# A change to a kernel

A Trainium2 kernel in raw Bass. Each change is traced through the code before it is run; then its result is given, and at the end why.

## The inputs

From the reference program:

~~~python
kernel_name = 'mk_conv_preact_d1_conv_nchw256_61aab5'
_drawn_inputs = setup_inputs
def setup_inputs(seed: int = 0):
    np.random.seed(seed)
    _w = jnp.asarray
    def _rec_inputs():
        import jax
        import jax.numpy as jnp
        _gk = jax.random.key(seed)
        x = -0.0002928 + 1 * jax.random.normal(jax.random.fold_in(_gk, 1), (4, 256, 64, 64), jnp.float32)
        return x
    x = _rec_inputs()
    def _L0_conv_setup():
        import jax, jax.numpy as jnp
        import numpy as np
        B, C, H, W = (4, 256, 64, 64)
        CQ = C // 4
        key = jax.random.key(seed)
        k1, k2, k3, k4, k5 = jax.random.split(key, 5)
        x = jax.random.normal(k1, (B, C, H, W), dtype=jnp.float32)
        Wq = jax.random.normal(k2, (CQ, C), dtype=jnp.float32) * (1.0 / np.sqrt(C))
        Wk = jax.random.normal(k3, (CQ, C), dtype=jnp.float32) * (1.0 / np.sqrt(C))
        Wv = jax.random.normal(k4, (C, C), dtype=jnp.float32) * (1.0 / np.sqrt(C))
        gamma = jax.random.normal(k5, (1,), dtype=jnp.float32)
        return {'x': x, 'Wq': Wq, 'Wk': Wk, 'Wv': Wv, 'gamma': gamma}
    _L0_conv_all = _L0_conv_setup()
    _L0_conv_in = {k: v for k, v in _L0_conv_all.items() if k in ('Wq', 'Wk', 'Wv', 'gamma', )}
    del _L0_conv_all
    return {
        "x": x,
        "L0_conv_Wq": _L0_conv_in["Wq"],
        "L0_conv_Wk": _L0_conv_in["Wk"],
        "L0_conv_Wv": _L0_conv_in["Wv"],
        "L0_conv_gamma": _L0_conv_in["gamma"],
    }
def setup_inputs(seed=0):
    import zlib
    import numpy as np
    out = dict(_drawn_inputs(seed))
    spreads = {}
    factors = {}
    for name, (base, spread) in spreads.items():
        noise = np.random.default_rng([zlib.crc32(name.encode()), seed]).standard_normal(out[name].shape)
        drawn = base * np.exp(spread * noise) if base else spread * noise
        out[name] = jnp.asarray(drawn.astype(out[name].dtype))
    for name, factor in factors.items():
        out[name] = (out[name] * factor).astype(out[name].dtype)
    return out
~~~

## The kernel

This version passes the check below. Parts that the changes do not touch are left out, as marked.

~~~python
import concourse.bass as bass
from concourse import mybir
from contextlib import ExitStack
def groupnorm_attention(nc, x, wqT, wkT, wvT, gamma, out):
    f32, f16, i32 = mybir.dt.float32, mybir.dt.float16, mybir.dt.int32
    ALU, ACT, AX = mybir.AluOpType, mybir.ActivationFunctionType, mybir.AxisListType
    BATCH, C, N = x.shape
    P = 128
    H = C // P
    CQ = wqT.shape[1]
    M = 256
    CPB = N // M
    K = BATCH * CPB
    T = N // P
    GT = 4
    G = T // GT
    GW = GT * M
    MB2 = M // P
    RING = 4
    FGW = 512
# ... lines 21 to 28 stand in the diff
    NQ = P // QP
    NB = M // QP
    CONSTS = 3 + 1 + 2 * NQ - 1
    EPS = 1e-5
    SHIFT = 8.0
    RSQRT_GUESS = 0x5F3759DF
    COEF = 22
    COEF_VAR = 10
# ... lines 37 to 51 stand in the diff
        def sb(name, shape, dt):
            return ctx.enter_context(nc.sbuf_tensor(name, shape, dt))
# ... lines 54 to 74 stand in the diff
        OT = sb("OT", [P, H, MB2, NQ, QP], f32)
        ATT = sb("ATT", [P, H, MB2, NQ, QP], f32)
# ... lines 77 to 84 stand in the diff
        alike = sb("alike", [P, P], f32)
        rden = sb("rden", [P, MB2], f32)
        stats = sb("stats", [P, H, NPC * 2, 6], f32)
        mv = sb("mv", [P, H, 2], f32)
        cm = sb("cm", [P, 32], f32)
        cv = sb("cv", [P, 32], f32)
        tm = sb("tm", [P, NG, GN], f32)
        tv = sb("tv", [P, NG, GN], f32)
        gmean = sb("gmean", [P, NG], f32)
        gvar = sb("gvar", [P, NG], f32)
        gr = sb("gr", [P, NG], f32)
        gt = sb("gt", [P, NG], f32)
        bm = sb("bm", [P, NG, GN], f32)
        br = sb("br", [P, NG, GN], f32)
        nmean = sb("nmean", [P, 32], f32)
# ... lines 100 to 108 stand in the diff
        x0_in = [sem(f"x0_in{i}") for i in range(NPC)]
        xin_in = sem("xin_in")
        xres_in = sem("xres_in")
        out_stored = [sem("out_stored0"), sem("out_stored1")]
        consts = sem("consts")
        places = sem("places")
        w_split = sem("w_split")
        w_hi = sem("w_hi")
        xin_read = sem("xin_read")
        x0_measured = sem("x0_measured")
        coef_step = sem("coef_step")
        coefs_ready = sem("coefs_ready")
        res_coefs = sem("res_coefs")
        xn_ready = sem("xn_ready")
        xh_ready = sem("xh_ready")
        xl_ready = [sem("xl_ready0"), sem("xl_ready1")]
# ... lines 125 to 136 stand in the diff
        mx_shared = sem("mx_shared")
        mxc_ready = sem("mxc_ready")
        mb_ready = sem("mb_ready")
        sub_ready = sem("sub_ready")
        exp_done = sem("exp_done")
        pl_ready = sem("pl_ready")
        weighed = sem("weighed")
        rden_ready = sem("rden_ready")
        osb_ready = sem("osb_ready")
        ot_ready = sem("ot_ready")
        osb_turned = sem("osb_turned")
        att_in = [sem(f"att_in{i}") for i in range(NQ)]
        res_ready = sem("res_ready")
        out_ready = sem("out_ready")
        last_ready = sem("last_ready")
        block = ctx.enter_context(nc.Block())
        def sc(s):
            k, g = divmod(s, G)
            first = (k % 2) * T * M + g * GW
# ... lines 156 to 172 stand in the diff
            for q in range(NPC):
# ... lines 174 to 179 stand in the diff
                b, j = divmod(k, CPB)
                sp.dma_start(xres[:, :, :], xv[b, :, :, j * M:(j + 1) * M]).then_inc(xres_in, 16)
            def store(k):
                b, j = divmod(k, CPB)
                if k == K - 1:
                    sp.wait_ge(last_ready, 1)
                else:
                    sp.wait_ge(out_ready, k + 1)
                sp.dma_start(ov[b, :, :, j * M:(j + 1) * M], RES[:, k % 2, :, :]).then_inc(out_stored[k % 2], 16)
            def regroup(k):
                sp.wait_ge(osb_turned, k + 1)
                if k > 0:
                    sp.wait_ge(out_ready, k)
                for q in range(NQ):
                    for i in range(NQ):
                        sp.dma_start(ATT[q * QP:(q + 1) * QP, :, :, i, :],
# ... lines 196 to 202 stand in the diff
                    regroup(k - 1)
                    store(k - 1)
                if k + 1 < K:
                    sp.wait_ge(res_ready, k + 1)
                    residual_input(k + 1)
                if b + 1 < BATCH:
                    p = j - STAT_FIRST + 1
                    if 0 <= p < NPC:
                        if p > 0:
                            sp.wait_ge(xin_read, b * NPC + p)
                        elif b > 0:
                            sp.wait_ge(xl_ready[1], NPC * (b + 1))
                            sp.wait_ge(xl_ready[0], NPC * (b + 1))
                        load(b + 1, p)
                    p = j - NORM_FIRST + 1
                    if j == STAT_FIRST + NPC - 1:
                        sp.wait_ge(xin_read, (b + 1) * NPC)
                        load(b + 1, 0)
# ... lines 221 to 226 stand in the diff
        @block.gpsimd
        def _(pool):
            pool.memset(V[:, :].rearrange("p (t w) -> p t w", w=VW)[:, :, C:C + 1], 1.0).then_inc(consts, 1)
            pool.memset(ident[:, :], 0.0).then_inc(consts, 1)
            pool.wait_ge(consts, 2)
            pool.affine_select(out=ident[:, :], in_=ident[:, :], compare_op=ALU.not_equal, fill=1.0,
                               base=0, pattern=[[-1, P]], channel_multiplier=1).then_inc(consts, 1)
            pool.memset(alike[:, :], 0.0).then_inc(consts, 1)
            for i, shift in enumerate(range(QP - P, P, QP)):
                pool.wait_ge(consts, 4 + i)
                pool.affine_select(out=alike[:, :], in_=alike[:, :], compare_op=ALU.not_equal, fill=1.0,
                                   base=shift, pattern=[[-1, P]], channel_multiplier=1).then_inc(consts, 1)
            for q in range(NPC):
                pool.wait_ge(xh_ready, 2 * q + 2)
                pool.tensor_tensor(XL[:, 1, piece(q)], x0[:, 1, piece(q)], XH[:, 1, piece(q)],
                                   ALU.subtract).then_inc(xl_ready[1], 1)
            def low_weights(s):
                pool.wait_ge(exp_done, s + 1)
                pool.tensor_tensor(PL[:, s % RING, :], sc(s), PH[:, s % RING, :], ALU.subtract).then_inc(pl_ready, 1)
            def residual(k):
                b = k // CPB
# ... lines 248 to 251 left out
                for h in range(H):
                    r = pool.tensor_scalar(RES[:, k % 2, h, :], xres[:, h, :], rscale[:, b % 2, h:h + 1],
                                           rbias[:, b % 2, h:h + 1], ALU.mult, ALU.add)
                r.then_inc(res_ready, 1)
            def add_attention(k):
                for q in range(NQ):
                    pool.wait_ge(att_in[q], 16 * NQ * (k + 1))
                pool.wait_ge(res_ready, k + 1)
                flat = "p h m q n -> p (h m q n)"
                r = RES[:, k % 2, :, :].rearrange("p h n -> p (h n)")
                pool.tensor_tensor(r, r, ATT[:, :, :, :, :].rearrange(flat), ALU.add).then_inc(out_ready, 1)
            def low_input(b, p):
                for h in range(H):
                    pool.wait_ge(xh_ready, 2 * (NPC * b + p) + h + 1)
                    pool.tensor_tensor(XL[:, h, piece(p)], xin[:, h, :], XH[:, h, piece(p)],
                                       ALU.subtract).then_inc(xl_ready[h], 1)
            for s in range(EXP_LEAD):
                low_weights(s)
            for n in range(K * G):
                k, g = divmod(n, G)
                b, j = divmod(k, CPB)
                if n + EXP_LEAD < K * G:
                    low_weights(n + EXP_LEAD)
                if g == 4:
                    residual(k)
                if g == 5 and k > 0:
                    add_attention(k - 1)
                if g == 6 and b + 1 < BATCH and NORM_FIRST <= j < NORM_FIRST + NPC:
                    low_input(b + 1, j - NORM_FIRST)
        @block.tensor
        def _(pe):
            mm = nc.tensor.matmul
            def project_fg(u, o):
                b, i = divmod(u, NFG)
# ... lines 286 to 301 stand in the diff
                        mm(o, xh, wvl[:, h, :], start=False, stop=False)
                        m = mm(o, xl, wvh[:, h, :], start=False, stop=h == H - 1)
                m.then_inc(v_ready, 1)
# ... lines 305 to 405 stand in the diff
                    act.wait_ge(weighed, s - RING + 1)
# ... lines 407 to 455 stand in the diff
                    for h in range(H):
                        nc.scalar.copy(XH[:, h, piece(p)], xin[:, h, :]).then_inc(xh_ready, 1)
        @block.vector
        def _(dve):
            ve = nc.vector
            def stepper(n, before):
                done = [before]
                def step(ins):
                    done[0] += 1
                    ins.then_inc(coef_step, 1)
                    dve.wait_ge(coef_step, n * COEF + done[0])
                return step, done
            def group_variances(n):
# ... lines 469 to 477 left out
                step(ve.tensor_reduce(gmean[:, :], tm[:, :, :], axis=AX.X, op=ALU.add))
# ... lines 479 to 481 left out
                step(ve.tensor_tensor(tm[:, :, :], tm[:, :, :], spread, ALU.subtract))
                step(ve.tensor_tensor(tm[:, :, :], tm[:, :, :], tm[:, :, :], ALU.mult))
                step(ve.tensor_tensor(tv[:, :, :], tv[:, :, :], tm[:, :, :], ALU.add))
                step(ve.tensor_reduce(gvar[:, :], tv[:, :, :], axis=AX.X, op=ALU.add))
                step(ve.tensor_scalar(gvar[:, :], gvar[:, :], 1.0 / GN, EPS, ALU.mult, ALU.add))
                assert done[0] == COEF_VAR
            def inverse_roots(n):
# ... lines 489 to 492 left out
                step(ve.tensor_scalar(gr[:, :].bitcast(i32), gt[:, :].bitcast(i32), -1.0, float(RSQRT_GUESS),
                                      ALU.mult, ALU.add))
                for _ in range(3):
                    step(ve.scalar_tensor_tensor(gt[:, :], gr[:, :], -0.5, gr[:, :], ALU.mult, ALU.mult))
                    step(ve.tensor_tensor(gt[:, :], gt[:, :], gvar[:, :], ALU.mult))
                    step(ve.scalar_tensor_tensor(gr[:, :], gt[:, :], 1.5, gr[:, :], ALU.add, ALU.mult))
                ve.transpose(nmean[:, :], bm[:, :, :].rearrange(flat))
                step(ve.tensor_copy(br[:, :, :], gr[:, :].unsqueeze(2).to_broadcast([P, NG, GN])))
                assert done[0] == COEF
                ve.transpose(nrstd[:, :], br[:, :, :].rearrange(flat)).then_inc(coefs_ready, 1)
                dve.wait_ge(coefs_ready, n + 1)
                ve.tensor_scalar(rscale[:, n % 2, :], nrstd[:, 0:H], 1.0, None, ALU.add)
                ve.scalar_tensor_tensor(rbias[:, n % 2, :], nmean[:, 0:H], -1.0, nrstd[:, 0:H],
# ... lines 506 to 532 stand in the diff
                    dve.wait_ge(places, 2)
                else:
# ... lines 535 to 545 stand in the diff
                if c > 0:
                    dve.wait_ge(sub_ready, c * G)
                ve.transpose(MB[:, 0:M], mxc[:, :].unsqueeze(2).to_broadcast([P, NB, QP])).then_inc(mb_ready, 1)
# ... lines 549 to 578 stand in the diff
                if k > 0:
                    for q in range(NQ):
                        dve.wait_ge(att_in[q], 16 * NQ * k)
                ve.transpose(OT[:, :, :, :, :].rearrange("p h m q n -> p h m (q n)"),
                             OSB[:, :, :].rearrange("p m (h c) -> p h m c", h=H)).then_inc(osb_turned, 1)
# ... lines 584 to 590 stand in the diff
            for i in range(NQ):
                last = ve.memset(place[i * QP:(i + 1) * QP, i, :], 1.0)
            last.then_inc(places, 1)
            ve.memset(cm[:, :], 0.0)
            ve.memset(cv[:, :], 1.0)
            for q in range(NPC):
                dve.wait_ge(x0_in[q], 16)
                for a in range(2 * q, 2 * q + 2):
                    for h in range(H):
                        last = ve.bn_stats(stats[:, h, a, :], x0[:, h, a * 512:(a + 1) * 512])
            last.then_inc(x0_measured, 1)
            dve.wait_ge(x0_measured, 1)
            group_variances(0)
            inverse_roots(0)
            for q in range(NPC + 1):
                if q < NPC:
                    for h in range(H):
                        last = normalise(x0[:, h, piece(q)], h)
                    last.then_inc(xn_ready, 1)
                if q > 0:
                    dve.wait_ge(xh_ready, 2 * q)
                    ve.tensor_tensor(XL[:, 0, piece(q - 1)], x0[:, 0, piece(q - 1)], XH[:, 0, piece(q - 1)],
                                     ALU.subtract).then_inc(xl_ready[0], 1)
                if q == 0:
# ... lines 615 to 666 stand in the diff
                        dve.wait_ge(xin_in, 16 * (2 * NPC * b + p + 1))
                        for a in range(2):
                            for h in range(H):
                                last = ve.bn_stats(stats[:, h, 2 * p + a, :], xin[:, h, a * 512:(a + 1) * 512])
                        last.then_inc(xin_read, 1)
                    if j == VARS_AT:
                        dve.wait_ge(xin_read, (b + 1) * NPC)
                        group_variances(b + 1)
                    if j == ROOTS_AT:
                        inverse_roots(b + 1)
                    if NORM_FIRST <= j < NORM_FIRST + NPC:
                        p = j - NORM_FIRST
                        dve.wait_ge(xin_in, 16 * (2 * NPC * b + NPC + p + 1))
# ... lines 680 to 682 left out
            divide(K - 1)
            scale_output(K - 1)
            add_residual(K - 1)
def kernel(**inputs):
# ... lines 687 to 692 left out
    arrays = {
        "x": x.reshape(b, c, hh * ww),
        "wqT": np.ascontiguousarray(np.transpose(inputs["L0_conv_Wq"])),
# ... lines 696 to 700 left out
    args = [nc.dram_tensor(n, a.shape, f32, kind="ExternalInput").ap() for n, a in arrays.items()]
# ... lines 702 to 705 left out
~~~

## The check

Each version is built for the chip and then run in the instruction-level simulator with its race detector on. The run must end, and the outputs must be finite and agree with the reference within bounds. A version can fail by a data race, a semaphore race, a deadlock, NaN or inf, wrong values, a read of memory that it has not written, or a refusal by the build. The simulator fills memory that was never written with NaN and refuses most reads of bytes that still belong to an earlier tile. The race detector takes semaphore waits and drains, with what follows from them, as order. Queue order serves between TensorE's matmuls and transposes, except in the row-tile case below; on another engine it does not order a compute instruction's write after an earlier compute instruction's read, whatever the distance. It also counts as data races, when nothing orders them, two engines on one PSUM bank and 32-partition quadrant, reads included; two matmuls from different row tiles of one tiling mode into one bank and quadrant; and two Pool instructions in which different Q7 cores both read or both write the same 16 partitions, the cores being counted from each operand's start partition. A wait on an engine's compute instruction covers its earlier compute instructions. Most reads of SBUF or PSUM bytes last written under another tensor's name are refused, padding included.

## Change 1, to the kernel above

~~~diff
--- before.py
+++ after.py
@@ -21,8 +21,8 @@
     NFG = N // FGW
     NPC = 4
     PC = N // NPC
-    VW = C + 2 + C
-    VL0 = C + 2
+    VW = 528
+    VL0 = 264
     GN = 8
     NG = 32 // GN
     QP = 32
@@ -37,15 +37,21 @@
     SUB_LEAD = 4
     EXP_LEAD = 3
     FG_FIRST = CPB - 3
-    V_FIRST = CPB - 1
+    OB = 3
     STAT_FIRST = 1
     VARS_AT = 5
     ROOTS_AT = 6
     NORM_FIRST = 7
     assert 2 * CQ == P and C == H * P and G == NFG == 8 and MB2 == 2 and CPB == 16
-    FG_AT = {(FG_FIRST, 3 + i): i for i in range(5)} | {(FG_FIRST + 1, 3 + i): 5 + i for i in range(3)}
-    V_AT = {(V_FIRST, 3 + i): i for i in range(4)}
-    V_LATE = {(0, 3 + i): 4 + i for i in range(4)}
+    MID, END = 0, 1
+    FG_AT = {place: i for i, place in enumerate(
+        [(FG_FIRST, g, END) for g in (0, 1, 3, 4, 5, 6)] + [(FG_FIRST + 1, g, END) for g in (0, 1)])}
+    V_AT = {place: i for i, place in enumerate(
+        [(CPB - 1, 0, END)] + [(CPB - 1, g, e) for g in (1, 3, 4, 5, 6) for e in (MID, END)])}
+    V_LATE = {place: len(V_AT) + i for i, place in enumerate(
+        [(0, 0, END), (0, 1, MID), (0, 1, END), (0, 3, MID), (0, 3, END)])}
+    NV = 2 * G
+    assert len(FG_AT) == NFG and len(V_AT) + len(V_LATE) == NV
     xv = x.rearrange("b (h p) n -> b p h n", p=P)
     ov = out.rearrange("b (h p) n -> b p h n", p=P)
     with ExitStack() as ctx:
@@ -54,21 +60,21 @@
         def sem(name):
             return ctx.enter_context(nc.semaphore(name))
         F1 = sb("F1", [P, N], f16)
-        G1 = sb("G1", [P, N], f16)
-        GL = sb("GL", [P, N], f16)
+        GG = sb("GG", [P, 2, N], f16)
+        G1, GL = GG[:, 0, :], GG[:, 1, :]
         V = sb("V", [P, T * VW], f16)
         XH = sb("XH", [P, H, N], f16)
         XL = sb("XL", [P, H, N], f16)
-        wqk = sb("wqk", [P, H, P], f32)
-        wv = sb("wv", [P, H, C], f32)
-        wqkh = sb("wqkh", [P, H, P], f16)
-        wqkl = sb("wqkl", [P, H, P], f16)
+        wqkh = sb("wqkh", [P, H, P + CQ], f16)
+        wqkl = sb("wqkl", [P, H, P + CQ], f16)
         wvh = sb("wvh", [P, H, C], f16)
         wvl = sb("wvl", [P, H, C], f16)
         gam = sb("gam", [P, 1], f32)
         ident = sb("ident", [P, P], f32)
         SC = sb("SC", [P, 2 * T * M], f32)
         x0 = SC[:, T * M:2 * T * M].rearrange("p (h n) -> p h n", h=H)
+        wqk = SC[:, 0:H * (P + CQ)].rearrange("p (h q) -> p h q", h=H)
+        wv = SC[:, H * (P + CQ):H * (P + CQ + C)].rearrange("p (h v) -> p h v", h=H)
         PH = sb("PH", [P, RING, GW], f16)
         PL = sb("PL", [P, RING, GW], f16)
         OSB = sb("OSB", [P, MB2, C], f32)
@@ -77,8 +83,9 @@
         RES = sb("RES", [P, 2, H, M], f32)
         xin = sb("xin", [P, H, PC], f32)
         xres = sb("xres", [P, H, M], f32)
-        MX = sb("MX", [P, 2 * M], f32)
-        MT = sb("MT", [P, 2 * M], f32)
+        XM = sb("XM", [P, GW], f32)
+        MX = sb("MX", [P, M], f32)
+        MT = sb("MT", [P, M], f32)
         mxs = sb("mxs", [P, NQ, NB], f32)
         mxc = sb("mxc", [P, NB], f32)
         place = sb("place", [P, NQ, NB], f32)
@@ -100,9 +107,8 @@
         nrstd = sb("nrstd", [P, 32], f32)
         rscale = sb("rscale", [P, 2, H], f32)
         rbias = sb("rbias", [P, 2, H], f32)
-        O = ctx.enter_context(nc.psum_tensor("O", [P, 2, MB2, 512], f32))
-        S = ctx.enter_context(nc.psum_tensor("S", [P, GW], f32))
-        XM = ctx.enter_context(nc.psum_tensor("XM", [P, 512], f32))
+        O = ctx.enter_context(nc.psum_tensor("O", [P, OB, 512], f32))
+        S = ctx.enter_context(nc.psum_tensor("S", [P, 2, GW], f32))
         MB = ctx.enter_context(nc.psum_tensor("MB", [P, 512], f32))
         mxq = MB[:, M:M + NB]
         w_in = sem("w_in")
@@ -125,12 +131,14 @@
         fg_ready = sem("fg_ready")
         fg_hi = sem("fg_hi")
         fg_done = sem("fg_done")
+        g_in = [sem(f"g_in{i}") for i in range(NFG)]
         v_ready = sem("v_ready")
         v_hi = sem("v_hi")
         v_done = sem("v_done")
         s_ready = sem("s_ready")
         s_stored = sem("s_stored")
         s_maxed = sem("s_maxed")
+        mx_ready = sem("mx_ready")
         mx_turned = sem("mx_turned")
         mxq_ready = sem("mxq_ready")
         mxs_ready = sem("mxs_ready")
@@ -156,17 +164,24 @@
             return SC[:, first:first + GW]
         def piece(p):
             return slice(p * PC, (p + 1) * PC)
-        def late_values(k, g):
+        def halves(u):
+            top, bottom = slice(0, CQ), slice(CQ, P)
+            return (bottom, top) if u % 2 else (top, bottom)
+        def bank(k, m):
+            return O[:, (MB2 * k + m) % OB, :]
+        def spare(k):
+            return O[:, (MB2 * k + 2) % OB, :]
+        def next_v(k, g, at):
             b, j = divmod(k, CPB)
-            if (j, g) in V_AT and b + 1 < BATCH:
-                return (b + 1) * G + V_AT[j, g]
-            if (j, g) in V_LATE and b > 0:
-                return b * G + V_LATE[j, g]
+            if (j, g, at) in V_AT and b + 1 < BATCH:
+                return (b + 1) * NV + V_AT[j, g, at]
+            if (j, g, at) in V_LATE and b > 0:
+                return b * NV + V_LATE[j, g, at]
             return None
-        def next_fg(k, g):
+        def next_fg(k, g, at):
             b, j = divmod(k, CPB)
-            if (j, g) in FG_AT and b + 1 < BATCH:
-                return (b + 1) * NFG + FG_AT[j, g]
+            if (j, g, at) in FG_AT and b + 1 < BATCH:
+                return (b + 1) * NFG + FG_AT[j, g, at]
             return None
         @block.sync
         def _(sp):
@@ -174,6 +189,7 @@
                 sp.dma_start(x0[:, :, piece(q)], xv[0, :, :, piece(q)]).then_inc(x0_in[q], 16)
             sp.dma_start(wqk[:, :, 0:CQ], wqT.rearrange("(h p) q -> p h q", p=P)).then_inc(w_in, 16)
             sp.dma_start(wqk[:, :, CQ:P], wkT.rearrange("(h p) q -> p h q", p=P)).then_inc(w_in, 16)
+            sp.dma_start(wqk[:, :, P:P + CQ], wqT.rearrange("(h p) q -> p h q", p=P)).then_inc(w_in, 16)
             sp.dma_start(wv[:, :, :], wvT.rearrange("(h p) v -> p h v", p=P)).then_inc(w_in, 16)
             sp.dma_start(gam[:, :], gamma).then_inc(w_in, 16)
             def residual_input(k):
@@ -196,7 +212,14 @@
                                      OT[i * QP:(i + 1) * QP, :, :, q, :]).then_inc(att_in[q], 16)
             def load(b, p):
                 sp.dma_start(xin[:, :, :], xv[b, :, :, piece(p)]).then_inc(xin_in, 16)
+            def double_g(u):
+                f, g = halves(u)
+                n = slice(u % NFG * FGW, (u % NFG + 1) * FGW)
+                sp.wait_ge(fg_done, u + 1)
+                sp.dma_start(GG[f, :, n], GG[g, :, n]).then_inc(g_in[u % NFG], 16)
             residual_input(0)
+            for u in range(NFG):
+                double_g(u)
             for k in range(K):
                 b, j = divmod(k, CPB)
                 if k > 0:
@@ -221,6 +244,9 @@
                     elif 0 < p < NPC:
                         sp.wait_ge(xl_ready[1], NPC * (b + 1) + p)
                         load(b + 1, p)
+                    for place, i in FG_AT.items():
+                        if place[0] == j:
+                            double_g((b + 1) * NFG + i)
             store(K - 1)
             for parity in range(2):
                 sp.wait_ge(out_stored[parity], 16 * K // 2)
@@ -286,16 +312,16 @@
                 for h in range(H):
                     pe.wait_ge(xl_ready[h], b * NPC + i // 2 + 1)
                 n = slice(i * FGW, (i + 1) * FGW)
+                w = slice(i % 2 * CQ, i % 2 * CQ + P)
                 for h in range(H):
-                    mm(o, wqkh[:, h, :], XH[:, h, n], start=h == 0, stop=False)
-                    mm(o, wqkl[:, h, :], XH[:, h, n], start=False, stop=False)
-                    m = mm(o, wqkh[:, h, :], XL[:, h, n], start=False, stop=h == H - 1)
+                    mm(o, wqkh[:, h, w], XH[:, h, n], start=h == 0, stop=False)
+                    mm(o, wqkl[:, h, w], XH[:, h, n], start=False, stop=False)
+                    m = mm(o, wqkh[:, h, w], XL[:, h, n], start=False, stop=h == H - 1)
                 m.then_inc(fg_ready, 1)
-            def project_v(u, pair):
-                g = u % G
-                for i in range(GT):
-                    t = g * GT + i
-                    o = O[:, pair, i // 2, (i % 2) * C:(i % 2 + 1) * C]
+            def project_v(u, bank):
+                for i in range(2):
+                    t = u % NV * 2 + i
+                    o = bank[:, i * C:(i + 1) * C]
                     for h in range(H):
                         xh, xl = XH[:, h, t * P:(t + 1) * P], XL[:, h, t * P:(t + 1) * P]
                         mm(o, xh, wvh[:, h, :], start=h == 0, stop=False)
@@ -305,101 +331,130 @@
             def scores(q):
                 k, g = divmod(q, G)
                 cols = slice((k % CPB) * M, (k % CPB + 1) * M)
-                if q > 0:
-                    pe.wait_ge(s_stored, q)
-                for i in range(GT):
-                    f = F1[:, (g * GT + i) * P:(g * GT + i + 1) * P]
-                    mm(S[:, i * M:(i + 1) * M], f, G1[:, cols], start=True, stop=False)
-                    m = mm(S[:, i * M:(i + 1) * M], f, GL[:, cols], start=False, stop=True)
-                m.then_inc(s_ready, 1)
-            def weigh(n):
+                def rows(a, i):
+                    t = (g + a) * GT + i
+                    return slice(t * P, (t + 1) * P)
+                def to(a, i):
+                    return S[:, a, i * M:(i + 1) * M]
+                for a in range(2):
+                    if q > 0:
+                        pe.wait_ge(s_maxed, q)
+                        pe.wait_ge(s_stored, q - 1 + a)
+                    for i in (0, 2):
+                        mm(to(a, i), F1[:, rows(a, i)], G1[:, cols], start=True, stop=False)
+                for i in (0, 2, 1, 3):
+                    for a, half in enumerate((slice(0, CQ), slice(CQ, P))):
+                        mm(to(a, i), F1[half, rows(a, i)], GL[half, cols], start=i % 2 == 1, stop=i % 2 == 0)
+                for a in range(2):
+                    for i in (1, 3):
+                        m = mm(to(a, i), F1[:, rows(a, i)], G1[:, cols], start=False, stop=True)
+                    m.then_inc(s_ready, 1)
+            def weigh(n, m):
                 k, g = divmod(n, G)
-                pe.wait_ge(pl_ready, n + 1)
+                o = bank(k, m)
                 for i in range(GT):
                     t = g * GT + i
                     vh = V[:, t * VW:t * VW + C + 1]
                     vl = V[:, t * VW + VL0:t * VW + VL0 + C]
-                    for m in range(MB2):
-                        o = O[:, k % 2, m, :]
-                        cols = slice(i * M + m * P, i * M + (m + 1) * P)
-                        mm(o[:, 0:C + 1], PH[:, n % RING, cols], vh, start=t == 0, stop=False)
-                        mm(o[:, 0:C], PH[:, n % RING, cols], vl, start=False, stop=False)
-                        w = mm(o[:, 0:C + 1], PL[:, n % RING, cols], vh, start=False, stop=t == T - 1)
-                w.then_inc(weighed, 1)
-            def share_maxima(c, bank):
+                    cols = slice(i * M + m * P, i * M + (m + 1) * P)
+                    mm(o[:, 0:C + 1], PH[:, n % RING, cols], vh, start=t == 0, stop=False)
+                    mm(o[:, 0:C], PH[:, n % RING, cols], vl, start=False, stop=False)
+                    w = mm(o[:, 0:C + 1], PL[:, n % RING, cols], vh, start=False, stop=t == T - 1)
+                if m == MB2 - 1:
+                    w.then_inc(weighed, 1)
+            def share_maxima(c, o):
                 pe.wait_ge(mxs_ready, c + 1)
-                mm(bank[:, 0:NQ * NB], alike[:, :], mxs[:, :, :].rearrange("p i j -> p (i j)"),
+                mm(o[:, 0:NQ * NB], alike[:, :], mxs[:, :, :].rearrange("p i j -> p (i j)"),
                    start=True, stop=True).then_inc(mx_shared, 1)
             def turn_output(k):
                 pe.wait_ge(osb_ready, MB2 * (k + 1))
                 for h in range(H):
                     for m in range(MB2):
-                        r = nc.tensor.transpose(O[:, k % 2, 0, h * M + m * P:h * M + (m + 1) * P],
+                        r = nc.tensor.transpose(spare(k)[:, h * M + m * P:h * M + (m + 1) * P],
                                                 OSB[:, m, h * P:(h + 1) * P], ident[:, :])
                 r.then_inc(ot_ready, 1)
             pe.wait_ge(consts, CONSTS)
             pe.wait_ge(w_split, 2)
-            for i in range(NFG + 3):
-                if i < NFG:
-                    if i >= 4:
-                        pe.wait_ge(fg_done, i - 3)
-                    project_fg(i, O[:, i // 2 % 2, i % 2, :])
-                if i >= 3:
-                    pe.wait_ge(fg_done, i - 2)
-                    scores(i - 3)
-            for g in range(G):
-                scores(G + g)
-                if g == 1:
-                    share_maxima(0, O[:, 0, 1, :])
-                    pe.wait_ge(mxc_ready, 1)
-                if g >= 2:
-                    pe.wait_ge(v_done, g - 1 if g < G - 1 else g)
-                project_v(g, (g + 1) % 2 if g < G - 1 else 1)
+            for i in range(NFG):
+                if i >= OB:
+                    pe.wait_ge(fg_done, i - OB + 1)
+                project_fg(i, O[:, i % OB, :])
+                if i % 2 == 1 and i >= 3:
+                    pe.wait_ge(fg_done, i - 1)
+                    if i == 3:
+                        pe.wait_ge(g_in[0], 16)
+                    scores((i // 2 - 1) * 2)
+            pe.wait_ge(fg_done, NFG)
+            scores(G - 2)
+            for u in range(NV):
+                if u >= 2:
+                    pe.wait_ge(v_done, u - 1)
+                project_v(u, O[:, u % 2, :])
+                if u % 2 == 1 and u < G:
+                    scores(G + u - 1)
+                if u == 8:
+                    share_maxima(0, O[:, 2, :])
+            def extra(k, g, at):
+                u = next_fg(k, g, at)
+                if u is not None:
+                    pe.wait_ge(osb_ready, MB2 * k)
+                    pe.wait_ge(mxc_ready, k + (2 if g > 2 else 1))
+                    pe.wait_ge(fg_done, u)
+                    project_fg(u, spare(k))
+                u = next_v(k, g, at)
+                if u is not None:
+                    pe.wait_ge(osb_ready, MB2 * k)
+                    pe.wait_ge(mxc_ready, k + (2 if g > 2 else 1))
+                    pe.wait_ge(v_done, u)
+                    project_v(u, spare(k))
             for n in range(K * G):
                 k, g = divmod(n, G)
-                b = k // CPB
-                if k + 2 < K:
+                b, j = divmod(k, CPB)
+                if g % 2 == 0 and k + 2 < K:
                     nb, i = divmod(k + 2, CPB)
                     if i == 0:
-                        pe.wait_ge(fg_done, nb * NFG + g + 1)
+                        pe.wait_ge(fg_done, nb * NFG + g + 2)
+                    if g == 0 and i % 2 == 0:
+                        pe.wait_ge(g_in[i // 2], 16 * (nb + 1))
                     scores(n + 2 * G)
-                if g == 2 and k == 0:
-                    pe.wait_ge(v_done, G)
-                u = next_fg(k, g)
-                if u is not None:
+                pe.wait_ge(pl_ready, n + 1)
+                if g == 0:
+                    pe.wait_ge(mxc_ready, k + 1)
+                    if j == FG_FIRST + 1 and b + 1 < BATCH:
+                        pe.wait_ge(fg_done, (b + 1) * NFG + 6)
+                    if j == FG_FIRST + 2 and b + 1 < BATCH:
+                        pe.wait_ge(fg_done, (b + 2) * NFG)
+                if j == 0:
+                    pe.wait_ge(v_done, b * NV + max(2 * g + 2, len(V_AT)) if b else NV)
+                if g == 0 and j == 1:
+                    pe.wait_ge(v_done, (b + 1) * NV)
+                weigh(n, 0)
+                extra(k, g, MID)
+                if g == 2 and k + 1 < K:
                     pe.wait_ge(osb_ready, MB2 * k)
-                    pe.wait_ge(mxc_ready, k + 2)
-                    pe.wait_ge(fg_done, u - 1)
-                    project_fg(u, O[:, (k + 1) % 2, u % 2, :])
-                u = late_values(k, g)
-                if u is not None:
-                    pe.wait_ge(osb_ready, MB2 * k)
-                    pe.wait_ge(mxc_ready, k + 2)
-                    pe.wait_ge(v_done, u)
-                    project_v(u, (k + 1) % 2)
-                if g == 0:
-                    if k >= 2:
-                        pe.wait_ge(osb_ready, MB2 * (k - 1))
-                    pe.wait_ge(mxc_ready, k + 1)
-                    if k % CPB in (FG_FIRST + 1, FG_FIRST + 2):
-                        pe.wait_ge(fg_done, min(b + 1, BATCH - 1) * NFG + (5 if k % CPB == FG_FIRST + 1 else 8))
-                if g == 0 and k % CPB == 0:
-                    pe.wait_ge(v_done, b * G + len(V_AT) if b else G - 1)
-                if g == 0 and k % CPB == 1:
-                    pe.wait_ge(v_done, (b + 1) * G)
-                if b > 0 and k % CPB == 0 and g >= len(V_AT):
-                    pe.wait_ge(v_done, b * G + g + 1)
-                weigh(n)
-                if g == 2 and k + 1 < K:
-                    share_maxima(k + 1, O[:, (k + 1) % 2, 1, :])
+                    if j == FG_FIRST and b + 1 < BATCH:
+                        pe.wait_ge(fg_done, (b + 1) * NFG + 2)
+                    if j == FG_FIRST + 1 and b + 1 < BATCH:
+                        pe.wait_ge(fg_done, (b + 2) * NFG)
+                    if j == CPB - 1:
+                        pe.wait_ge(v_done, (b + 1) * NV + 3)
+                    if j == 0 and b > 0:
+                        pe.wait_ge(v_done, b * NV + len(V_AT) + 3)
+                    share_maxima(k + 1, spare(k))
+                if g == 0 and k > 0:
+                    pe.wait_ge(osb_ready, MB2 * (k - 1) + 1)
+                weigh(n, 1)
+                extra(k, g, END)
             turn_output(K - 1)
         @block.scalar
         def _(act):
             def store(q):
                 act.wait_ge(s_ready, q + 1)
+                if q % 2 == 1:
+                    act.wait_ge(s_maxed, q)
                 if q >= 2 * G:
                     act.wait_ge(pl_ready, q - 2 * G + 1)
-                nc.scalar.activation(sc(q), S[:, :], ACT.Copy).then_inc(s_stored, 1)
+                nc.scalar.activation(sc(q), S[:, q % 2, :], ACT.Copy).then_inc(s_stored, 1)
             def exps(s):
                 act.wait_ge(sub_ready, s + 1)
                 if s >= RING:
@@ -407,49 +462,57 @@
                 nc.scalar.activation(PH[:, s % RING, :], sc(s), ACT.Exp, bias=SHIFT)
                 nc.scalar.activation(sc(s), sc(s), ACT.Exp, bias=SHIFT).then_inc(exp_done, 1)
             def round_fg(u, o):
+                f, g = halves(u)
                 n = slice(u % NFG * FGW, (u % NFG + 1) * FGW)
                 act.wait_ge(fg_ready, u + 1)
-                nc.scalar.copy(F1[0:CQ, n], o[0:CQ, :])
-                nc.scalar.copy(G1[CQ:P, n], o[CQ:P, :])
-                nc.scalar.copy(G1[0:CQ, n], o[CQ:P, :]).then_inc(fg_hi, 1)
-            def round_v(u, pair):
-                first = u % G * GT * VW
-                vh = V[:, first:first + GT * VW].rearrange("p (t w) -> p t w", w=VW)[:, :, 0:C]
+                nc.scalar.copy(F1[f, n], o[f, :])
+                nc.scalar.copy(G1[g, n], o[g, :]).then_inc(fg_hi, 1)
+            def round_v(u, o):
+                first = u % NV * 2 * VW
+                vh = V[:, first:first + 2 * VW].rearrange("p (t w) -> p t w", w=VW)[:, :, 0:C]
                 act.wait_ge(v_ready, u + 1)
-                nc.scalar.copy(vh, O[:, pair, :, :].rearrange("p m (t c) -> p (m t) c", c=C)).then_inc(v_hi, 1)
-            act.wait_ge(w_in, 64)
+                nc.scalar.copy(vh, o.rearrange("p (t c) -> p t c", c=C)).then_inc(v_hi, 1)
+            def extra(k, g, at):
+                u = next_fg(k, g, at)
+                if u is not None:
+                    round_fg(u, spare(k))
+                u = next_v(k, g, at)
+                if u is not None:
+                    round_v(u, spare(k))
+            act.wait_ge(w_in, 80)
             nc.scalar.copy(wqkh[:, :, :], wqk[:, :, :])
             nc.scalar.copy(wvh[:, :, :], wv[:, :, :]).then_inc(w_hi, 1)
             for q in range(NPC):
                 act.wait_ge(xn_ready, q + 1)
                 for h in range(H):
                     nc.scalar.copy(XH[:, h, piece(q)], x0[:, h, piece(q)]).then_inc(xh_ready, 1)
-            for i in range(NFG + 3):
-                if i < NFG:
-                    round_fg(i, O[:, i // 2 % 2, i % 2, :])
-                if i >= 3:
+            for i in range(NFG):
+                round_fg(i, O[:, i % OB, :])
+                if i % 2 == 1 and i >= 3:
+                    if i == 3:
+                        for h in range(H):
+                            act.wait_ge(xl_ready[h], NPC)
                     store(i - 3)
-            for g in range(G):
-                if g == 0:
-                    for h in range(H):
-                        act.wait_ge(xl_ready[h], NPC)
-                store(G + g)
-                round_v(g, (g + 1) % 2 if g < G - 1 else 1)
-                if g >= G - EXP_LEAD:
-                    exps(g - G + EXP_LEAD)
+                    store(i - 2)
+            store(G - 2)
+            store(G - 1)
+            for u in range(NV):
+                round_v(u, O[:, u % 2, :])
+                if u % 2 == 1 and u < G:
+                    store(G + u - 1)
+                    store(G + u)
+            for s in range(EXP_LEAD):
+                exps(s)
             for n in range(K * G):
                 k, g = divmod(n, G)
                 b, j = divmod(k, CPB)
-                if k + 2 < K:
-                    store(n + 2 * G)
-                u = next_fg(k, g)
-                if u is not None:
-                    round_fg(u, O[:, (k + 1) % 2, u % 2, :])
-                u = late_values(k, g)
-                if u is not None:
-                    round_v(u, (k + 1) % 2)
                 if n + EXP_LEAD < K * G:
                     exps(n + EXP_LEAD)
+                if g % 2 == 0 and k + 2 < K:
+                    store(n + 2 * G)
+                    store(n + 2 * G + 1)
+                extra(k, g, MID)
+                extra(k, g, END)
                 if g == 6 and b + 1 < BATCH and NORM_FIRST <= j < NORM_FIRST + NPC:
                     p = j - NORM_FIRST
                     act.wait_ge(xn_ready, (b + 1) * NPC + p + 1)
@@ -506,27 +569,33 @@
                                         ALU.mult, ALU.mult).then_inc(res_coefs, 1)
             def normalise(buf, h):
                 return ve.tensor_scalar(buf, buf, nmean[:, h:h + 1], nrstd[:, h:h + 1], ALU.subtract, ALU.mult)
-            def maximum(q, half):
-                g = q % G
-                part = sc(q)[:, half * 2 * M:(half + 1) * 2 * M]
-                if half == 0:
+            def fold_maxima(c):
+                dve.wait_ge(s_maxed, G * (c + 1))
+                if c > 0:
+                    dve.wait_ge(mx_turned, c)
+                ve.tensor_reduce(MX[:, :], XM[:, :].rearrange("p (i m) -> p m i", i=GT), axis=AX.X,
+                                 op=ALU.max).then_inc(mx_ready, 1)
+            def maximum(q):
+                c, g = divmod(q, G)
+                scores = S[:, q % 2, :]
+                dve.wait_ge(s_ready, q + 1)
+                if g == 0:
+                    return
+                if g == 1:
+                    dve.wait_ge(s_stored, q)
+                    if c > 0:
+                        dve.wait_ge(mx_ready, c)
+                    ve.tensor_tensor(XM[:, :], scores, sc(q - 1), ALU.max).then_inc(s_maxed, 2)
+                    return
+                if q % 2 == 0:
                     dve.wait_ge(s_stored, q + 1)
-                if q > 0 or half > 0:
-                    dve.wait_ge(s_maxed, 2 * q + half)
-                if g == 0 and half == 0:
-                    ve.tensor_copy(XM[:, :], part).then_inc(s_maxed, 1)
-                    return
-                if g == G - 1 and half == 1:
-                    if q >= 2 * G:
-                        dve.wait_ge(mx_turned, q // G)
-                    ve.tensor_tensor(MX[:, :], part, XM[:, :], ALU.max).then_inc(s_maxed, 1)
-                else:
-                    ve.tensor_tensor(XM[:, :], part, XM[:, :], ALU.max).then_inc(s_maxed, 1)
+                dve.wait_ge(s_maxed, q + 1 if q % 2 == 0 else q - 1)
+                ve.tensor_tensor(XM[:, :], scores, XM[:, :], ALU.max).then_inc(s_maxed, 1)
             def quadrant_maxima(c):
-                dve.wait_ge(s_maxed, 2 * G * (c + 1))
+                dve.wait_ge(mx_ready, c + 1)
                 ve.transpose(MT[:, :], MX[:, :]).then_inc(mx_turned, 1)
                 dve.wait_ge(mx_turned, c + 1)
-                ve.tensor_reduce(mxq, MT[:, :].rearrange("p (e j n) -> p j e n", e=2, j=NB), axis=AX.XY,
+                ve.tensor_reduce(mxq, MT[:, :].rearrange("p (j n) -> p j n", j=NB), axis=AX.X,
                                  op=ALU.max).then_inc(mxq_ready, 1)
                 dve.wait_ge(mxq_ready, c + 1)
                 if c == 0:
@@ -535,11 +604,11 @@
                     dve.wait_ge(mx_shared, c)
                 ve.tensor_tensor(mxs[:, :, :], place[:, :, :], mxq.unsqueeze(1).to_broadcast([P, NQ, NB]),
                                  ALU.mult).then_inc(mxs_ready, 1)
-            def column_maxima(c, bank):
+            def column_maxima(c, o):
                 dve.wait_ge(mx_shared, c + 1)
                 if c > 0:
                     dve.wait_ge(mb_ready, c)
-                ve.tensor_reduce(mxc[:, :], bank[:, 0:NQ * NB].rearrange("p (i j) -> p j i", i=NQ), axis=AX.X,
+                ve.tensor_reduce(mxc[:, :], o[:, 0:NQ * NB].rearrange("p (i j) -> p j i", i=NQ), axis=AX.X,
                                  op=ALU.max).then_inc(mxc_ready, 1)
             def spread_maxima(c):
                 dve.wait_ge(mxc_ready, c + 1)
@@ -549,30 +618,40 @@
             def subtract(s):
                 k = s // G
                 dve.wait_ge(mb_ready, k + 1)
+                dve.wait_ge(s_stored, s + 1)
                 tile = sc(s).rearrange("p (i m) -> p i m", i=GT)
                 ve.tensor_tensor(tile, tile, MB[:, 0:M].unsqueeze(1).to_broadcast([P, GT, M]),
                                  ALU.subtract).then_inc(sub_ready, 1)
             def low_fg(u, o):
+                f, g = halves(u)
                 n = slice(u % NFG * FGW, (u % NFG + 1) * FGW)
                 dve.wait_ge(fg_hi, u + 1)
-                ve.tensor_tensor(F1[CQ:P, n], o[0:CQ, :], F1[0:CQ, n], ALU.subtract)
-                ve.tensor_tensor(GL[0:CQ, n], o[CQ:P, :], G1[CQ:P, n], ALU.subtract)
-                ve.tensor_tensor(GL[CQ:P, n], o[CQ:P, :], G1[CQ:P, n], ALU.subtract).then_inc(fg_done, 1)
-            def low_v(u, pair):
-                first = u % G * GT * VW
-                group = V[:, first:first + GT * VW].rearrange("p (t w) -> p t w", w=VW)
+                ve.tensor_tensor(F1[g, n], o[f, :], F1[f, n], ALU.subtract)
+                ve.tensor_tensor(GL[g, n], o[g, :], G1[g, n], ALU.subtract).then_inc(fg_done, 1)
+            def low_v(u, o):
+                first = u % NV * 2 * VW
+                group = V[:, first:first + 2 * VW].rearrange("p (t w) -> p t w", w=VW)
                 dve.wait_ge(v_hi, u + 1)
-                ve.tensor_tensor(group[:, :, VL0:VL0 + C], O[:, pair, :, :].rearrange("p m (t c) -> p (m t) c", c=C),
+                ve.tensor_tensor(group[:, :, VL0:VL0 + C], o.rearrange("p (t c) -> p t c", c=C),
                                  group[:, :, 0:C], ALU.subtract).then_inc(v_done, 1)
+            def extra(k, g, at):
+                u = next_fg(k, g, at)
+                if u is not None:
+                    low_fg(u, spare(k))
+                u = next_v(k, g, at)
+                if u is not None:
+                    low_v(u, spare(k))
             def divide(k):
                 dve.wait_ge(weighed, (k + 1) * G)
-                ve.reciprocal(rden[:, :], O[:, k % 2, :, C]).then_inc(rden_ready, 1)
+                for m in range(MB2):
+                    r = ve.reciprocal(rden[:, m:m + 1], bank(k, m)[:, C:C + 1])
+                r.then_inc(rden_ready, 1)
             def scale_output(k):
                 dve.wait_ge(rden_ready, k + 1)
                 if k > 0:
                     dve.wait_ge(osb_turned, k)
                 for m in range(MB2):
-                    ve.tensor_scalar(OSB[:, m, :], O[:, k % 2, m, 0:C], rden[:, m:m + 1], gam[:, :],
+                    ve.tensor_scalar(OSB[:, m, :], bank(k, m)[:, 0:C], rden[:, m:m + 1], gam[:, :],
                                      ALU.mult, ALU.mult).then_inc(osb_ready, 1)
             def turn_blocks(k):
                 dve.wait_ge(osb_ready, MB2 * (k + 1))
@@ -584,7 +663,7 @@
             def add_residual(k):
                 dve.wait_ge(res_ready, k + 1)
                 dve.wait_ge(ot_ready, 1)
-                ve.tensor_tensor(RES[:, k % 2, :, :], O[:, k % 2, 0, :].rearrange("p (h m) -> p h m", h=H),
+                ve.tensor_tensor(RES[:, k % 2, :, :], spare(k).rearrange("p (h m) -> p h m", h=H),
                                  RES[:, k % 2, :, :], ALU.add).then_inc(last_ready, 1)
             ve.memset(place[:, :, :], 0.0).then_inc(places, 1)
             dve.wait_ge(places, 1)
@@ -615,52 +694,51 @@
                     dve.wait_ge(w_hi, 1)
                     ve.tensor_tensor(wqkl[:, :, :], wqk[:, :, :], wqkh[:, :, :], ALU.subtract).then_inc(w_split, 1)
                     ve.tensor_tensor(wvl[:, :, :], wv[:, :, :], wvh[:, :, :], ALU.subtract).then_inc(w_split, 1)
-            for i in range(NFG + 3):
-                if i < NFG:
-                    low_fg(i, O[:, i // 2 % 2, i % 2, :])
-                if i >= 3:
-                    maximum(i - 3, 0)
-                    maximum(i - 3, 1)
-            for g in range(G):
-                if g == 0:
+            for i in range(NFG):
+                low_fg(i, O[:, i % OB, :])
+                if i % 2 == 1 and i >= 3:
+                    maximum(i - 2)
+                    maximum(i - 3)
+            maximum(G - 1)
+            maximum(G - 2)
+            fold_maxima(0)
+            for u in range(NV):
+                low_v(u, O[:, u % 2, :])
+                if u % 2 == 1 and u < G:
+                    maximum(G + u)
+                    maximum(G + u - 1)
+                if u == 5:
                     quadrant_maxima(0)
-                if g == 1:
-                    column_maxima(0, O[:, 0, 1, :])
+                if u == G - 1:
+                    fold_maxima(1)
+                if u == 10:
+                    column_maxima(0, O[:, 2, :])
                     spread_maxima(0)
-                if g < G - 1:
-                    maximum(G + g, 0)
-                low_v(g, (g + 1) % 2 if g < G - 1 else 1)
-                if g < G - 1:
-                    maximum(G + g, 1)
-                if g >= G - SUB_LEAD:
-                    subtract(g - G + SUB_LEAD)
+            for s in range(SUB_LEAD):
+                subtract(s)
             for n in range(K * G):
                 k, g = divmod(n, G)
                 b, j = divmod(k, CPB)
-                q = n + 2 * G - 1
-                if q < K * G:
-                    maximum(q, 0)
                 if g == 0 and k > 0:
                     divide(k - 1)
+                    scale_output(k - 1)
+                if g % 2 == 0 and k + 2 < K:
+                    maximum(n + 2 * G + 1)
                 if n + SUB_LEAD < K * G:
                     subtract(n + SUB_LEAD)
-                if g == 0 and k > 0:
-                    scale_output(k - 1)
-                if q < K * G:
-                    maximum(q, 1)
+                if g % 2 == 0 and k + 2 < K:
+                    maximum(n + 2 * G)
+                if g == 7 and k + 2 < K:
+                    fold_maxima(k + 2)
+                if g == 1 and k > 0:
+                    turn_blocks(k - 1)
                 if g == 1 and k + 1 < K:
                     quadrant_maxima(k + 1)
-                if g == 1 and k > 0:
-                    turn_blocks(k - 1)
                 if g == 3 and k + 1 < K:
-                    column_maxima(k + 1, O[:, (k + 1) % 2, 1, :])
+                    column_maxima(k + 1, spare(k))
                     spread_maxima(k + 1)
-                u = next_fg(k, g)
-                if u is not None:
-                    low_fg(u, O[:, (k + 1) % 2, u % 2, :])
-                u = late_values(k, g)
-                if u is not None:
-                    low_v(u, (k + 1) % 2)
+                extra(k, g, MID)
+                extra(k, g, END)
                 if g == 5 and b + 1 < BATCH:
                     if STAT_FIRST <= j < STAT_FIRST + NPC:
                         p = j - STAT_FIRST
~~~

### Trace

1. Hunks in order.
 - Constants: `VW = 528`, `VL0 = 264`, `OB = 3`; new place tables for f/g (8 units) and values (16 two-tile units).
 - Buffers: G1 and GL become halves of GG; wqk and wv become views of SC columns 0..895; wqkh/wqkl gain 64 columns; XM moves to SBUF; MX and MT halve; O has 3 banks and S has 2x1024 columns.
 - Semaphores: `g_in[8]` and `mx_ready` appear.
 - Helpers `halves`, `bank`, `spare`; a third wqk DMA; `double_g` on sync.
 - TensorE: `project_fg`, `project_v`, `scores`, `weigh` per m, start-up and main loop.
 - ScalarE: `store`, rounding, `w_in` 80, loop order.
 - VectorE: `fold_maxima`, `maximum`, low parts, `divide`, loop order.

2. Space. O is 3 banks, S is 2x4 KiB = 4 banks, MB is 1: eight. SBUF change: V +896, wqk/wv −3072, XM +4096, MX/MT −2048, wqkh/wqkl +512, net +384 B. The large tensors sum to 204,288 B and the small ones add under 2 KiB, which leaves over 6 KiB below about 208 KiB.

3. Do wqk and wv in SC collide with scores? They occupy part of `sc(0)`. The first write there is `store(0)`, after `s_ready` 1. TensorE began after `w_split` 2, and VectorE raised that after `w_hi`, so both readers are finished. Five DMAs match `act.wait_ge(w_in, 80)`. The tensor is SC throughout. x0 lies in the other half; `store(8)` follows ScalarE's `xl_ready` waits at i == 3. Closed.

4. Layout of f and g. Columns of wqk are q,k,q. Even units take 0..127, odd ones 64..191, so q lands at the top for even and the bottom for odd, as `halves` says. F1[f] holds high f, F1[g] low f; G1[g] and GL[g] hold g, and the DMA copies both into the other half. In `scores(q)`, q even, `rows(a, i)` lies in chunk g+a: a=0 is even with high f on top, a=1 odd with high f at the bottom. The half matmul therefore gives high f times low g; only low times low is dropped, a rounding-level term.

5. Row tiles. Do halves 0..63 and 64..127 meet in one bank? a=0 always uses the top half and S banks 0-1, a=1 the bottom half and banks 2-3. Within a bank the order is full i=0 (start), half i=0 (stop), half i=1 (start), full i=1. The Trainium skill says a start clears a bank's bits, not its data; here column block 0 is complete before block 1 starts. No two row tiles of one mode share a bank.

6. Counts of `s_maxed`. `maximum(1)` adds 2 (total 2), `maximum(0)` returns, `maximum(3)` waits 2 and gives 3, `maximum(2)` waits 3 and gives 4; 7 then 6 gives 8. `fold_maxima(0)` waits 8. `maximum(9)` waits `mx_ready` 1 before rewriting XM, then gives 10. After any pair (q, q+1) the value is q+2, which `scores` awaits.
   ScalarE against VectorE on S: `store(1)` waits `s_maxed` 1, met only by the jump to 2; `store(3)` waits 3, after `maximum(3)`. Even slots are stored first, since `maximum(2)` waits `s_stored` 3. While `store(3)` reads slot 1, `maximum(2)` reads slot 0. No bank is shared.

7. Start-up. fg i=3 reuses bank 0 after `fg_done` 1; `scores(0)` waits `fg_done` 2 and `g_in[0]`. ScalarE rounds 0..3, then stores 0 and 1; VectorE does `low_fg` 0..3, then `maximum(1)`, `maximum(0)`. Values alternate banks 0 and 1 behind `v_done` u−1. `share_maxima(0)` uses bank 2, last held by fg 5, after `quadrant_maxima(0)` at u=5; `column_maxima(0)` comes at u=10. No circle.

8. O rotation. `spare(k)` equals bank(k−1,1) and bank(k+1,0); bank(k,1) equals bank(k−1,0). `weigh(n, 1)` at g=0 waits `osb_ready` 2(k−1)+1, so the m=0 readers are finished; every use of the spare waits 2k. `weigh(n, 0)` at g=0 waits `mxc_ready` k+1 plus projection counts: j=14 needs 6 fg units (six places at j=13), j=15 all 8, j=0 at least 11 values, j=1 all 16. `share_maxima` sees 2 fg units at j=13, 8 at j=14, 3 values at j=15, 14 at j=0. Each equals the units issued before it.
   Could `v_done` (b+1)*16+3 at j=15 hang in the last batch? The block requires `k + 1 < K`; k=63 is excluded.

9. V overwritten early? Unit u holds tiles of group u//2. At j=15: unit 0 after weigh g=0, unit 2 after g=1, unit 4 after g=3, unit 10 (group 5) after g=6. ScalarE writes after `v_ready`, which follows those weighs on TensorE. At j=0, g=5 waits 12 units and g=6 waits 14; unit 15 is issued at g=3. Closed.

10. F1 and GG overwritten early? At j=13 scores for j=15 run: groups 0,1 at g=0, while units 0 and 1 are projected at g=0 and 1; unit 2 at g=3 after g=2; unit 5 at g=6 after g=4. Units 6 and 7 come at j=14, when next-batch scores need `fg_done` 2,4,6,8. The GG copies' reads are covered: TensorE waits `g_in[i // 2]` at 16*(nb+1) before later projections.

11. Sync order. At k=14, g=0 TensorE needs `g_in[0]` 32. Sync issues it in step 13 after `store(12)` (Pool, n=109) and `residual_input(14)` (Pool n=108). Pool n=109 needs `exp_done` 113, hence weigh(108) and subtract(112) at VectorE n=108, all ahead of TensorE n=112. The copies' own `fg_done` waits reach unit 5 at n=110. No circle.

12. Remaining VectorE hazards. rden: `divide(63)` rewrites it after `scale_output(62)` m=1 read it; `turn_blocks(62)` waits `osb_ready` 126 between. MX is rewritten after `mx_turned`. `spread_maxima(k+1)` waits `sub_ready` 8(k+1), met by subtract(8k+7) at that same n. `subtract` now waits `s_stored`. The final transposes use spare(63) = bank 2, freed by `osb_ready`.

13. Forecast: no fault followed. The riskiest new access is the half-row matmuls into S beside full ones; the fixed a-to-bank mapping in `to(a, i)` closes it. Next is `store` against `maximum`, closed by `act.wait_ge(s_maxed, q)`. A pass is expected.

Verdict before the run: it passes the check (chance of passing: 82 in 100).

### Result

The version passed the check. It also gave the right result on a Trainium2 chip.

## Why change 1 passed

A near version failed with a data race:

~~~text
RaceCondition: Single-core race (core 0)
READ(GG) without proper synchronization with prior op WRITE(GG) that updates g_in1 to 16, but this READ only waited on g_in1 >= 0. The prior op is SDMA packets on HWDGE queue of SP (qSPDynamicHW) engines 0,1,2,3,4,5,6,7,8,9,10,11,12,13,14,15 (#11 on engine 0).
Prior Instruction I-65 :  SP DMACopy wait:S[fg_done]>=2 out=[dt.float16@GG_set+524800:[[8192, 64], [4096, 2], [1, 512]]] in=[dt.float16@GG_set+512:[[8192, 64], [4096, 2], [1, 512]]] queue=qSPDynamicHW mode=Copy oob_is_err=True cce_op=AluOpType.bypass single_packet=False ant_dge_precooked=False  update:S[g_in1]+=16
[cut]
~~~

From that version to this one:

~~~diff
--- before.py
+++ after.py
@@ -415,5 +415,5 @@
                     if i == 0:
                         pe.wait_ge(fg_done, nb * NFG + g + 2)
-                    if g == 0 and i % 2 == 0 and k + 2 > 2:
+                    if g == 0 and i % 2 == 0:
                         pe.wait_ge(g_in[i // 2], 16 * (nb + 1))
                     scores(n + 2 * G)
@@ -426,5 +426,5 @@
                         pe.wait_ge(fg_done, (b + 2) * NFG)
                 if j == 0:
-                    pe.wait_ge(v_done, b * NV + 2 * g + 2 if b else NV)
+                    pe.wait_ge(v_done, b * NV + max(2 * g + 2, len(V_AT)) if b else NV)
                 if g == 0 and j == 1:
                     pe.wait_ge(v_done, (b + 1) * NV)
~~~

The easiest break is the first score read of a copied chunk. `double_g` fills the other half of `GG` by DMA, and `fg_done` only shows that the engines wrote the source half. Start-up waits `pe.wait_ge(g_in[0], 16)`, enough for blocks 0 and 1, whose columns 0..511 lie in chunk 0. At k=0, g=0 the loop calls `scores(16)` for block 2, columns 512..767, in chunk 1. There i=2 and nb=0, so `pe.wait_ge(g_in[i // 2], 16 * (nb + 1))` waits `g_in[1]` for 16. The waits inside `scores` are on `s_maxed` and `s_stored`; neither follows from that copy.

The near version guarded the wait with `k + 2 > 2`, false exactly at k=0. Its message fits: I-65 writes GG at 524800 = 64*8192+512 from offset 512, which is `double_g(1)`, and the read waited `g_in1 >= 0`. The reader is not named; likely a TensorE matmul of `scores(16)` on `G1` or `GL`.

The deciding rule comes from the message and the check: a DMA's data is ordered for a reader only by semaphore waits and drains, with what follows from them; here it is the wait on the copy's own semaphore. The Trainium skill's DMA page agrees that only the full 16 means all data landed.

The trace in hindsight. The forecast was right. The near fault's risk was covered only in part: step 7 closes `g_in[0]`, and step 10 quotes the `g_in[i // 2]` wait to protect the copies' reads from later projections. No step asks who orders the first read of chunks 1 to 7 after their copies, yet that same line does it. Recounted and holding: 384 B of net growth, `s_maxed` equal to q+2 after each pair, 6, 8, 11 and 16 projection units, `g_in[0]` at 32 for k=14. The pass settles for the simulator the half-row matmuls of step 5 and the S sharing of step 6; the separate chip result was correct too.

To carry over. When a change makes a DMA copy part of an operand, find the first read of each copied chunk, including the first loop trip, and check that the reader waits on that chunk's DMA semaphore at its full count rather than only on the source's semaphore.
